# A change to a kernel

A Trainium2 kernel in raw Bass. Each change is traced through the code before it is run; then its result is given, and at the end why.

## The inputs

From the reference program:

~~~python
kernel_name = 'mk_xattn_ffn_d1_seqx_r2_d04c1f'
~~~

The reference program's inputs, by name, type and shape:

~~~text
x: float32 [8, 512, 512]
ctx_1024: float32 [8, 77, 512]
mask_BxSxS2_bk1: bool [8, 512, 77]
L0_xattn_W_merge: float32 [512, 512]
L0_xattn_b_merge: float32 [512]
L0_ffn_sim_matrix: float32 [512, 16]
L0_ffn_gates: float32 [16]
L0_ffn_q_proj: float32 [16, 512, 64]
L0_ffn_k_proj: float32 [16, 512, 64]
L0_ffn_v_proj: float32 [16, 512, 64]
L0_ffn_o_proj: float32 [16, 64, 512]
~~~

## The kernel

This version passes the check below. Parts that the changes do not touch are left out, as marked.

~~~python
from contextlib import ExitStack
import concourse.bass as bass
from concourse import mybir
ALU = mybir.AluOpType
ACT = mybir.ActivationFunctionType
AX = mybir.AxisListType
F32 = mybir.dt.float32
F32R = mybir.dt.float32r
U8 = mybir.dt.uint8
U32 = mybir.dt.uint32
P = 128
NEG_INF = -1.0e9
CAUSAL_FILL = -1.0e30
LN_EPS = 1e-5
NORM_FLOOR = 1e-12
HEAD_SCALE = 0.125
# ... lines 17 to 44 left out
GATES_1_SLOT, GATES_3_SLOT = 0, 1
ADD_AT = {0: (), 1: (0, 1), 2: (2,), 3: (3,), 4: (4,), 5: (5,), 6: (6,), 7: (7,)}
SUM_SLOT, NORM_SLOT, H_T_SLOT = 2, 4, 6
# ... lines 48 to 54 left out
SCORE_4_SLOT, ATT_4_SLOT = 3, 4
# ... lines 56 to 59 left out
class Seq:
# ... lines 61 to 65 left out
    def now(self):
        return self.base + self.k
# ... lines 68 to 79 left out
def cross_attention_then_experts_kernel(nc, x, x_t, ctx_in, mask, merge_t, bias, sim, gates, w_qkv, w_o, out):
    B, S, D = x.shape
    C = ctx_in.shape[1]
    E = sim.shape[1]
    DH = w_qkv.shape[2] // E // 3
    TILES = S // P
    KC = D // P
    Q3 = 3 * DH
# ... lines 88 to 92 left out
    N_TILES = B * TILES
# ... lines 94 to 99 left out
    with whole:
        def sb(name, shape, dt=F32):
            return whole.enter_context(nc.sbuf_tensor(name, shape, dt))
        def ps(name):
            return whole.enter_context(nc.psum_tensor(name, [P, 512], F32))
        def sem(name):
            return whole.enter_context(nc.semaphore(name))
# ... lines 107 to 138 left out
        neg_half = sb("neg_half", [P, TILES])
        eps = sb("eps", [P, 1])
# ... lines 141 to 144 left out
        room = sb("room", [P, C])
        att = pair("att", [P, TILES, CP])
        merge = pair("merge", [P, D])
# ... lines 148 to 155 left out
        X2 = sb("X2", [P, D])
        H = sb("H", [P, D])
        hT = [(sb(f"hT{p}_hi", [P, D], F32R), hT_lo_over[p]) for p in range(2)]
        acc = [sb(f"acc{k}", [P, Q3]) for k in range(2)]
        nat = [sb(f"nat{p}", [P, 5 * DH]) for p in range(2)]
        kT_lo = sb("kT_lo", [P, S], F32R)
        probs = [sb(f"probs{p}", [P, S]) for p in range(2)]
# ... lines 163 to 168 left out
        resid = [sb(f"resid{p}", [P, D]) for p in range(2)]
        RW = sb("RW", [P, TILES, E])
        stats = sb("b_stats", [P, 6])
        mv = sb("b_mv", [P, 2])
        pow_tmp = sb("pow_tmp", [P, 2])
        pow_out = [sb(f"pow_out{p}", [P, 2]) for p in range(2)]
# ... lines 175 to 180 left out
        top = sb("top", [P, 8])
        top_at = sb("top_at", [P, 8], U32)
        spare = sb("spare", [P, 2])
        gate_bias = sb("gate_bias", [P, 1])
# ... lines 185 to 190 stand in the diff
        x_first = [X2[:], resid[0][:], resid[1][:], spare_wo[:, 6, :], spare_wo[:, 5, :]]
        xt_first = [XT[0][:], XT[1][:], probs[0][:], probs[1][:], spare_wo[:, 4, :]]
        x_next, xt_next = spare_wo[:, 7, :], probs[0][:]
        merge_first = ([mixedT[n // 2][:, n % 2 * 2:n % 2 * 2 + 2, :].rearrange("p c l -> p (c l)") for n in range(4)],
# ... lines 195 to 202 left out
        psQ = [ps(f"psQ{k}") for k in range(4)]
# ... lines 204 to 232 left out
        ctx_raw_in, ctx_dumped, centred = sem("ctx_raw_in"), sem("ctx_dumped"), sem("centred")
        merge_in, G_part, G_hi, G_lo = sem("merge_in"), sem("G_part"), sem("G_hi"), sem("G_lo")
        cs_in, cs_hi, cs_lo = sem("cs_in"), sem("cs_hi"), sem("cs_lo")
# ... lines 236 to 242 stand in the diff
        qkv_summed, expert_added = sem("qkv_summed"), sem("expert_added")
        nat_ready = sem("nat_ready")
        v_hi, v_lo = sem("v_hi"), sem("v_lo")
# ... lines 246 to 248 left out
        mix_hi, mix_lo, mix_used = sem("mix_hi"), sem("mix_lo"), sem("mix_used")
        st_gates = sem("st_gates")
        spread_in, last_in = sem("spread_in"), [sem(f"last_in{u}") for u in range(4)]
        mix_made = sem("mix_made")
        even_projected, y_ready = sem("even_projected"), sem("y_ready")
        gate_in_ready, gate_exp_ready, rw_ready = sem("gate_in_ready"), sem("gate_exp_ready"), sem("rw_ready")
        own_done = sem("own_done")
        MOVES, HIS, OWN_STEPS = 24, 14, 4 * (3 + 5) + 4
        LOOP = B - 4
        PLACED = 32
        def bodies(eng, body, seqs):
            body(0, True, False)
            body(1, True, True)
            with eng.Fori(0, LOOP) as n:
# ... lines 263 to 270 left out
        def is_first(b):
            return isinstance(b, int) and b == 0
        def live(n, limit_n):
            return not isinstance(n, int) or n < limit_n
        def first_tile(b, j):
            return is_first(b) and j == 0
        def is_whole(t1):
            return isinstance(t1, int) and t1 < WHOLE
        def job_lists(k, b, qkv, lead):
            j, g = divmod(k, PAIRS)
            prepare = qkv and live(TILES * b + j + 1, N_TILES)
            cross = qkv and live(TILES * b + j + X1_LEAD, N_TILES)
            own = k >= LEAD
            return j, g, prepare, cross, (qkv if own else lead), (b if own else b - 1)
        def first_col(g):
            return E if g == 0 else 0
        def last_batch(ab):
            return isinstance(ab, int) and ab == B - 1
# ... lines 289 to 297 left out
        def bank_jobs(k, b, qkv, lead):
            j, g, prepare, cross, attn, ab = job_lists(k, b, qkv, lead)
            return (["probs"] * (attn and job(PROBS_T_AT, k, b) is not None)
                    + ["score"] * (is_first(b) and k == SCORE_4_SLOT)
                    + ["sum"] * (prepare and g == SUM_SLOT)
                    + ["score"] * (cross and g == X1_SCORE_SLOT and not first_tile(b, j))
                    + ["h"] * (prepare and g == H_T_SLOT)
                    + ["score"] * (first_tile(b, j) and g == H_T_SLOT)
                    + ["qk"] * (tile_copies(k, b, qkv, lead) is not None)
# ... lines 307 to 329 left out
        with nc.Block() as block:
            @block.sync
            def _(sp):
                moves = Seq()
                sp.dma_start(ctx_first[0], ctx_in[0]).then_inc(ld_ctx[0], 16)
                for n in range(TILES):
# ... lines 336 to 338 left out
                    if n == 1:
                        sp.dma_start(bias_f, bias).then_inc(ld_bias, 16)
                        sp.dma_start(sim_f, sim.rearrange("(c p) e -> p c e", p=P)).then_inc(ld_sim, 16)
                for n in range(TILES):
                    sp.dma_start(merge_raw[:, n, :], merge_t[:, n * D:(n + 1) * D]).then_inc(ld_merge[n], 16)
# ... lines 344 to 350 left out
                def keep_x2(t):
                    sp.wait_ge(stats_ready, t + 1)
                    sp.dma_start(row(x2_dram, t), X2[:]).then_inc(st_x2, 16)
                def load_x2(t):
                    sp.wait_ge(st_x2, 16 * t)
                    sp.wait_ge(h_ready, t)
                    sp.dma_start(X2[:], row(x, t)).then_inc(x2_in, 16)
                def load_x1(t1, q, h_moved):
                    sp.wait_ge(moved, h_moved)
                    sp.dma_start(H[:], row(x, t1)).then_inc(x1_in, 16)
# ... lines 361 to 368 left out
                def store_gates(b, h, gates_moved):
                    gate = gates_dram[bass.ds(b, 1), h].rearrange("a e l -> (a e) l")
                    sp.wait_ge(moved_lo, gates_moved)
# ... lines 372 to 419 left out
                def body(b, qkv, lead):
                    for k in range(SLOTS):
                        j, g, prepare, cross, attn, ab = job_lists(k, b, qkv, lead)
# ... lines 423 to 435 left out
                        if prepare and g == SUM_SLOT + 1:
# ... lines 437 to 442 left out
                        if prepare and g == NORM_SLOT + 1 and live(t + 2, N_TILES):
                            load_x2(t + 2)
                        if is_first(b) and qkv and k in WO_LOAD_AT:
# ... lines 446 to 448 left out
                        if is_first(b) and qkv and k == 9:
# ... lines 450 to 458 left out
                        if attn and job(STORE_Y_AT, k, b) is not None:
# ... lines 460 to 470 left out
            def _(pool):
# ... lines 472 to 475 left out
                pool.memset(neg_half[:], -0.5).then_inc(pool_init, 1)
                pool.memset(eps[:], LN_EPS).then_inc(pool_init, 1)
                pool.memset(half_e, -0.5).then_inc(pool_init, 1)
                pool.wait_ge(pool_init, 5)
                def limits(t1, q, p):
                    pool.drain()
                    pool.tensor_scalar(room[:], MASK[:, q, :], -1.0, -3.0e38, ALU.add, ALU.mult)
                    pool.drain()
                    pool.tensor_scalar(limit[p][:], room[:], NEG_INF, None, ALU.add).then_inc(limit_ready, 1)
                def x1_power(t1, p):
# ... lines 486 to 494 stand in the diff
                    pool.tensor_tensor(pow_out[p][:, 0:1], pow_tmp[:, 0:1], neg_half[:, 0:1], ALU.pow
                                       ).then_inc(pow_done, 1)
                    if padded:
                        pool.tensor_scalar(pow_tmp[:, 1:2], mv[:, 1:2], float(D), None, ALU.mult)
                    pool.drain()
                    for _ in range(2):
                        pool.tensor_tensor(pow_tmp[:, 1:2], pow_tmp[:, 1:2], pow_out[p][:, 0:1], ALU.mult)
                        pool.drain()
                    pool.tensor_scalar(pow_tmp[:, 1:2], pow_tmp[:, 1:2], NORM_FLOOR ** 2, None, ALU.max)
                    pool.drain()
                    pool.tensor_tensor(pow_out[p][:, 1:2], pow_tmp[:, 1:2], neg_half[:, 0:1], ALU.pow
                                       ).then_inc(norm_done, 1)
                pool.wait_ge(ld_mask, 16)
                for n in range(TILES):
                    if n >= 2:
                        pool.wait_ge(x1_max_ready, n - 1)
                    limits(n, n, n % 2)
                    x1_power(n, n % 2)
                    if n == 1:
                        pool.wait_ge(ld_sim, 16)
                        pool.tensor_tensor(sim_sq, sim_f, sim_f, ALU.mult)
                        for width in (2, 1):
                            pool.drain()
                            last = pool.tensor_tensor(sim_sq[:, 0:width, :], sim_sq[:, 0:width, :],
                                                      sim_sq[:, width:2 * width, :], ALU.add)
# ... lines 520 to 527 left out
                limits(TILES, TILES, 0)
                x1_power(TILES, 0)
                powers(0, 0, padded=True)
# ... lines 531 to 533 left out
                                   base=0, pattern=[[-1, P]], channel_multiplier=1).then_inc(pool_init, 1)
                def body(b, qkv, lead):
                    for k in range(SLOTS):
                        j, g, prepare, cross, attn, ab = job_lists(k, b, qkv, lead)
# ... lines 538 to 553 stand in the diff
                moves = Seq()
                def centre(src, dump, n):
                    act.activation(dump, src, ACT.Copy, scale=-1.0 / D, accum_out=ctx_mean[:, 0:1]).then_inc(ctx_dumped, 1)
                    act.wait_ge(ctx_dumped, n + 1)
                    act.activation(src, src, ACT.Identity, bias=ctx_mean[:, 0:1]).then_inc(centred, 1)
                def copy_whole_ctx():
                    for c in (0, 2):
                        act.wait_ge(moved, moves.step())
                        act.activation(ctx_f[0][:, c:c + 2, 0:C], ctx_bank(psT[moves.bank()]), ACT.Copy
                                       ).then_inc(moved_lo, 1)
                def copy_ctx(chunks=(0, 2), whole=None):
                    for c in chunks:
                        act.wait_ge(moved, moves.step())
                        if whole is not None:
                            act.activation(whole[:, c:c + 2, 0:C], ctx_bank(psT[moves.bank()]), ACT.Copy
                                           ).then_inc(whole_ctx, 1)
                        act.activation(ctxT[:, c:c + 2, 0, 0:C], ctx_bank(psT[moves.bank()]), ACT.Copy
                                       ).then_inc(moved_hi, 1)
                def copy_rows(p):
                    act.wait_ge(moved, moves.step())
                    act.activation(hT[p][0][:], psT[moves.bank()][:], ACT.Copy).then_inc(moved_hi, 1)
                def turned_high(t1, p):
                    act.wait_ge(xt_in, 16 * (t1 - X1_LEAD + 1))
                    act.activation(hT[p][0][:], XT[p][:], ACT.Copy).then_inc(xt_hi, 1)
                def x1_exp(t1, p):
                    act.wait_ge(x1_max_ready, t1 + 1)
                    act.activation(sc[p][:], sc[p][:], ACT.Exp, bias=x1_max[p][:, 0:1], accum_out=x1_sum[p][:]
                                   ).then_inc(x1_exp_done, 1)
                def x1_high(t1, q, p, batch):
                    act.wait_ge(x1_inv_ready, t1 + 1)
                    if q == 0 and not is_first(batch):
                        act.wait_ge(G_part, TILES * batch)
                    act.activation(att[0][:, q, 0:C], sc[p][:], ACT.Copy, scale=x1_inv[p][:, 0:1]).then_inc(att_hi, 1)
                def slice_high(t):
                    act.wait_ge(cs_in, 16 * (t + 1))
                    act.activation(cs[0][0:C, :], cs_raw[0:C, :], ACT.Copy).then_inc(cs_hi, 1)
                def w_high(g):
                    act.wait_ge(ld_w[g], 16)
                    act.activation(Wv[0][:, :, w_cols(g)], W_raw[:, :, w_cols(g)], ACT.Copy).then_inc(w_hi, 1)
                def merge_high(n):
                    act.wait_ge(ld_merge[n], 16)
                    act.activation(merge_first[0][n], merge_raw[:, n, :], ACT.Copy).then_inc(merge_hi, 1)
                def G_high(n):
                    act.wait_ge(G_part, TILES * (n + 1))
                    act.activation(G[0][0:C, :], psO[0:C, :], ACT.Copy).then_inc(G_hi, 1)
                def load_spread(b, h):
# ... lines 600 to 602 left out
                    if not is_first(b) or h:
# ... lines 604 to 615 left out
                act.activation(bias_hi, bias_f, ACT.Copy).then_inc(bias_made, 1)
# ... lines 617 to 633 left out
                act.activation(gate_e, gate_e, ACT.Exp, scale=-1.0).then_inc(gate_e_made, 1)
# ... lines 635 to 641 left out
                act.activation(simn[0], sim_f, ACT.Copy).then_inc(sim_hi, 1)
# ... lines 643 to 651 left out
                def body(b, qkv, lead):
                    for k in range(SLOTS):
                        j, g, prepare, cross, attn, ab = job_lists(k, b, qkv, lead)
                        t = TILES * b + j
                        t1, p1, q1 = t + X1_LEAD, (j + 1) % 2, (j + 1) % TILES
                        if qkv and is_first(b) and k == SCORE_4_SLOT:
                            moves.step()
                        if qkv and is_first(b) and k == PAIRS:
                            act.wait_ge(pool_init, 8)
                            act.activation(ident_r[:], ident[:], ACT.Copy).then_inc(const_ready, 1)
                            act.activation(causal_r[:], causal_f, ACT.Copy).then_inc(const_ready, 1)
                        if qkv and is_first(b) and k in WO_AT:
                            n = WO_AT[k]
                            act.wait_ge(ld_wo[2 * n // OC], 16)
                            act.activation(Wo[0][:, n, :], Wo_raw[:, n, :], ACT.Copy).then_inc(wo_hi, 1)
                        if qkv and k == SPREAD_SLOT:
                            load_spread(b, 0)
                        if attn and job(SCALE_AT, k, b) is not None:
                            i = job(SCALE_AT, k, b)
                            rows = probs[i % 2][:, 0:(i + 1) * P]
                            act.wait_ge(inv_made, TILES * ab + i + 1)
                            act.activation(rows, rows, ACT.Copy, scale=p_inv[i % 2][:, 0:1]).then_inc(probs_scaled, 1)
                        if attn and job(PROBS_T_AT, k, b) is not None:
                            i = job(PROBS_T_AT, k, b)
                            act.wait_ge(moved, moves.step())
                            if not is_first(ab) or i >= 2:
                                act.wait_ge(valued, 2 * ab + i // 2)
                            act.activation(keys_of(probsT[i // 2][0], i),
                                           psT[moves.bank()][:, 0:(i + 1) * P].rearrange("p (s l) -> p s l", l=P),
                                           ACT.Copy).then_inc(moved_hi, 1)
                        if cross and g == X1_HIGH_SLOT and not is_whole(t1):
# ... lines 683 to 694 stand in the diff
                            act.wait_ge(moved, moves.step())
                            if not isinstance(b, int) or bt >= 1:
                                act.wait_ge(scored, TILES * bt)
                                act.wait_ge(valued, 2 * bt)
                            src = psT[moves.bank()][:, 0:2 * P].rearrange("p (a s) -> p a s", a=2)
                            act.activation(qkT[:, :, i * P:(i + 1) * P], src, ACT.Copy).then_inc(moved_hi, 1)
                            act.activation(V[0][:, i, :, :], v_twice(i), ACT.Copy).then_inc(v_hi, 1)
                        if qkv and k in GATES_T_AT:
                            moves.step()
                        if qkv and k == CENTRE_AT and live(b + 2, B):
                            act.wait_ge(ctx_raw_in, 16 * (b + 1))
                            centre(ctx_raw[0:C, :], probs[0][0:C, :], b + 2)
# ... lines 707 to 710 left out
                        if attn and job(MIX_AT, k, b) is not None:
# ... lines 712 to 714 left out
                            if not isinstance(m, int) or m >= 2:
                                act.wait_ge(mix_used, m - 1)
                            act.activation(mixedT[0][:, 2 * (u % 2):2 * (u % 2) + 2, :], spread[:, 2 * u:2 * u + 2, :], ACT.Copy
                                           ).then_inc(mix_hi, 1)
                        if attn and job(SCORES_AT, k, b) is not None:
                            i = job(SCORES_AT, k, b)
                            act.wait_ge(neg_max_ready, TILES * ab + i + 1)
                            act.activation(probs[i % 2][:, 0:(i + 1) * P], score_bank(i, ab)[:, 0:(i + 1) * P], ACT.Exp,
                                           bias=neg_mx[i % 2][:, 1:2], scale=HEAD_SCALE,
                                           accum_out=p_sum[i % 2][:]).then_inc(exp_done, 1)
                        if attn and job(VALUES_AT, k, b) is not None:
                            h = job(VALUES_AT, k, b)
                            act.wait_ge(valued, 2 * ab + h + 1)
                            act.activation(attT[:], value_bank(h, ab)[:, 0:2 * P], ACT.Copy).then_inc(attT_out, 1)
                        if qkv and g == GATES_1_SLOT:
# ... lines 730 to 739 stand in the diff
                            x1_high(t1, q1, p1, b + (j + X1_LEAD) // TILES)
                        if qkv and g == SLICE_SLOT and live(t + 2, N_TILES):
                            slice_high(t + 2)
                bodies(act, body, [(moves, MOVES)])
            @block.vector
            def _(dve):
                own, moves, his = Seq(), Seq(), Seq()
                def link(ins):
                    ins.then_inc(own_done, 1)
                    dve.wait_ge(own_done, own.step())
                def lo(dst, cols, dst_hi, view=None):
                    moves.step()
                    bank = psT[moves.bank()]
                    src = bank[:, cols] if view is None else view(bank)
                    dve.wait_ge(moved_hi, his.step())
                    dve.tensor_tensor(dst, src, dst_hi.bitcast(F32), ALU.subtract).then_inc(moved_lo, 1)
                def low_rows(p):
                    lo(hT[p][1][:], slice(0, D), hT[p][0][:])
                def turned_low(t1, p):
                    dve.wait_ge(xt_hi, t1 - WHOLE + 1)
                    dve.tensor_tensor(hT[p][1][:], XT[p][:], hT[p][0][:].bitcast(F32), ALU.subtract).then_inc(xt_lo, 1)
# ... lines 761 to 763 left out
                def x1_moments(t1, p, tile):
                    dve.bn_stats(x1_stats[:], tile)
                    dve.drain()
                    dve.bn_aggr(x1_mv[:], x1_stats[:])
                    dve.drain()
                    if not isinstance(t1, int) or t1 >= 2:
                        dve.wait_ge(x1_scale_ready, t1 - 1)
                    dve.tensor_scalar(x1_var[p][:], x1_mv[:, 1:2], LN_EPS, float(D), ALU.add, ALU.mult
                                      ).then_inc(x1_var_ready, 1)
                def x1_limit(t1, p):
                    dve.wait_ge(moved, moves.step())
                    bank = psT[moves.bank()]
                    if is_whole(t1):
                        dve.wait_ge(x1_scale_ready, t1 + 1)
                        dve.wait_ge(limit_ready, t1 + 1)
                        dve.scalar_tensor_tensor(out=sc[p][:], in0=bank[:, 0:C], scalar=x1_scale[p][:, 0:1],
                                                 in1=limit[p][:], op0=ALU.mult, op1=ALU.min).then_inc(moved_lo, 1)
                    else:
                        dve.tensor_copy(sc[p][:], bank[:, CP:CP + C])
                        dve.drain()
                        dve.tensor_tensor(sc[p][:], bank[:, 0:C], sc[p][:], ALU.add).then_inc(moved_lo, 1)
                        dve.drain()
                        dve.wait_ge(x1_scale_ready, t1 + 1)
                        dve.wait_ge(limit_ready, t1 + 1)
                        dve.scalar_tensor_tensor(out=sc[p][:], in0=sc[p][:], scalar=x1_scale[p][:, 0:1],
                                                 in1=limit[p][:], op0=ALU.mult, op1=ALU.min)
                    dve.drain()
# ... lines 791 to 794 left out
                def x1_low(t1, q, p):
                    dve.wait_ge(att_hi, t1 + 1)
                    dve.scalar_tensor_tensor(out=att[1][:, q, 0:C], in0=sc[p][:], scalar=x1_inv[p][:, 0:1],
                                             in1=att[0][:, q, 0:C].bitcast(F32), op0=ALU.mult, op1=ALU.subtract
                                             ).then_inc(att_lo, 1)
                def slice_low(t):
                    dve.wait_ge(cs_hi, t + 1)
                    dve.tensor_tensor(cs[1][0:C, :], cs_raw[0:C, :], cs[0][0:C, :].bitcast(F32), ALU.subtract
                                      ).then_inc(cs_lo, 1)
                def w_low(g):
                    dve.wait_ge(w_hi, g + 1)
                    cols = w_cols(g)
                    dve.tensor_tensor(Wv[1][:, :, cols], W_raw[:, :, cols], Wv[0][:, :, cols].bitcast(F32),
                                      ALU.subtract).then_inc(w_lo, 1)
                def merge_low(n):
                    dve.wait_ge(merge_hi, n + 1)
                    dve.tensor_tensor(merge_first[1][n], merge_raw[:, n, :], merge_first[0][n].bitcast(F32), ALU.subtract
                                      ).then_inc(merge_lo, 1)
                def G_low(n):
                    dve.wait_ge(G_hi, n + 1)
                    dve.tensor_tensor(G[1][0:C, :], psO[0:C, :], G[0][0:C, :].bitcast(F32), ALU.subtract).then_inc(G_lo, 1)
                def add_x2(t):
                    n = moves.step()
                    dve.wait_ge(moved, n)
                    if t is not None:
                        dve.wait_ge(x2_in, 16 * t)
                    dve.tensor_tensor(X2[:], psT[moves.bank()][:], X2[:], ALU.add).then_inc(moved_lo, 1)
                    return n
                def row_stats(n, padded=False):
                    dve.wait_ge(moved_lo, n)
                    dve.bn_stats(stats[:], X2[:])
                    dve.drain()
                    last = dve.bn_aggr(mv[:], stats[:])
                    if padded:
# ... lines 829 to 838 stand in the diff
                                             in1=neg_sig[:], op0=ALU.mult, op1=ALU.add)
                    dve.drain()
                def gates_1(t):
                    link(dve.max(top[:], logit[:]))
                    dve.tensor_scalar(gate_bias[:], top[:, 0:1], -1.0, 0.0, ALU.mult, ALU.min).then_inc(gate_in_ready, 1)
                    dve.max_index(top_at[:], top[:], logit[:])
                    link(dve.tensor_scalar(none_open[:], top[:, 0:1], 0.0, -1.0, ALU.is_le, ALU.mult))
                    link(dve.tensor_scalar(spare[:], top_at[:, 0:2], -float(E), none_open[:, 0:1], ALU.add, ALU.mult))
                def gates_3(t, j):
                    dve.wait_ge(gate_exp_ready, t + 1)
                    link(dve.scalar_tensor_tensor(out=weight[:], in0=logit[:], scalar=0.0, in1=gate_exp[:],
                                                  op0=ALU.is_gt, op1=ALU.mult))
                    for n in range(2):
                        link(dve.scalar_tensor_tensor(out=weight[:], in0=rev[:], scalar=spare[:, n:n + 1], in1=weight[:],
                                                      op0=ALU.is_equal, op1=ALU.add))
                    link(dve.tensor_reduce(gate_sum[:], weight[:], AX.X, ALU.add))
                    link(dve.reciprocal(gate_inv[:], gate_sum[:]))
                    dve.tensor_scalar(RW[:, j, :], weight[:], gate_inv[:, 0:1], None, ALU.mult).then_inc(rw_ready, 1)
                def add_experts(b, j, g):
                    n = SLOTS * b + PAIRS * j + g
                    dve.wait_ge(qkv_summed, n + 1)
                    if g == 0:
                        dve.wait_ge(rw_ready, TILES * b + j + 1)
                    for e in range(2):
                        src = psQ[g % 4][:, first_col(g) + e * Q3:first_col(g) + (e + 1) * Q3]
                        w = RW[:, j, 2 * g + e:2 * g + e + 1]
                        if g == 0:
                            dve.tensor_scalar(acc[e][:], src, w, None, ALU.mult).then_inc(expert_added, 1)
                        else:
                            dve.wait_ge(expert_added, 2 * n + e - 1)
                            dve.scalar_tensor_tensor(out=acc[e][:], in0=src, scalar=w, in1=acc[e][:],
                                                     op0=ALU.mult, op1=ALU.add).then_inc(expert_added, 1)
                dve.memset(ctxT[:].bitcast(F32), 0.0)
                for part in range(2):
                    dve.memset(att[part][:].bitcast(F32), 0.0)
                dve.memset(cs[0][:].bitcast(F32), 1.0)
                dve.memset(cs[1][:].bitcast(F32), 0.0).then_inc(dve_init, 1)
                dve.wait_ge(pool_init, 5)
                dve.wait_ge(ld_x[0], 16)
# ... lines 878 to 883 left out
                dve.tensor_tensor(bias_lo, bias_f, bias_hi.bitcast(F32), ALU.subtract).then_inc(bias_made, 1)
# ... lines 885 to 908 left out
                link(dve.tensor_scalar(gate_e, gate_e, 1.0, None, ALU.add))
                link(dve.reciprocal(gate_e, gate_e))
                link(dve.tensor_scalar(neg_sig[:], gate_e, -1.0, None, ALU.mult))
                slice_low(0)
                G_low(0)
                dve.wait_ge(sim_rooted, 1)
                for c in range(KC):
                    last = dve.tensor_tensor(sim_f[:, c, :], sim_f[:, c, :], sim_rn, ALU.mult)
# ... lines 917 to 919 left out
                x2_moved = add_x2(None)
                row_stats(x2_moved, padded=True)
                dve.wait_ge(sim_hi, 1)
                dve.tensor_tensor(simn[1], sim_f, simn[0].bitcast(F32), ALU.subtract).then_inc(sim_lo, 1)
                low_ctx()
                normalise(0, 0)
                w_low(0)
# ... lines 927 to 933 stand in the diff
                        t = TILES * b + j
                        tp = j % 2
                        t1, p1, q1 = t + X1_LEAD, (j + 1) % 2, (j + 1) % TILES
                        if attn and job(INVERT_AT, k, b) is not None:
# ... lines 938 to 940 left out
                            if not isinstance(b, int) or a >= 2:
                                dve.wait_ge(probs_scaled, a - 1)
                            dve.reciprocal(p_inv[i % 2][:], p_sum[i % 2][:]).then_inc(inv_made, 1)
                        if qkv and g == GATES_1_SLOT:
                            dve.wait_ge(qkv_summed, SLOTS * b + k + 1)
                            read_logits(t, tp)
                            gates_1(t)
                        if qkv and g == GATES_3_SLOT:
# ... lines 949 to 963 stand in the diff
                            if g == ATT_4_SLOT + 1:
                                x1_low(TILES, 0, 0)
                            if g == ATT_4_SLOT + 2:
                                dve.wait_ge(x1_in, 32)
                                x1_moments(t1, p1, x_next)
                        if is_first(b) and qkv and k == PAIRS + 1:
                            x1_low(X1_LEAD, 1, 1)
                        if qkv and g == PAIRS - 1:
                            dve.wait_ge(expert_added, 2 * (SLOTS * b + k + 1))
                            qk_of = [a[:, 0:2 * DH].rearrange("p (a d) -> p a d", a=2).unsqueeze(2).broadcast_to(
                                [P, 2, 2, DH]) for a in acc]
                            dve.tensor_tensor(nat[tp][:, 0:4 * DH].rearrange("p (a r d) -> p a r d", a=2, r=2),
                                              qk_of[0], qk_of[1], ALU.add).then_inc(nat_ready, 1)
                            dve.tensor_tensor(nat[tp][:, 4 * DH:5 * DH], acc[0][:, 2 * DH:Q3], acc[1][:, 2 * DH:Q3],
                                              ALU.add).then_inc(nat_ready, 1)
                        if qkv and is_first(b) and k in WO_AT:
                            n = WO_AT[k]
                            dve.wait_ge(wo_hi, n + 1)
                            dve.tensor_tensor(Wo[1][:, n, :], Wo_raw[:, n, :], Wo[0][:, n, :].bitcast(F32),
                                              ALU.subtract).then_inc(wo_lo, 1)
                        if attn and job(Y_AT, k, b) is not None:
# ... lines 985 to 991 left out
                            dve.tensor_tensor(resid[i % 2][:], project_banks(i // 2, ab)[i % 2][:], resid[i % 2][:], ALU.add
                                              ).then_inc(y_ready, 1)
                        if attn and job(SCORES_AT, k, b) is not None:
# ... lines 995 to 998 left out
                            dve.tensor_scalar(neg_mx[i % 2][:, 1:2], neg_mx[i % 2][:, 0:1], HEAD_SCALE, None, ALU.mult
                                              ).then_inc(neg_max_ready, 1)
                        if attn and job(PROBS_T_AT, k, b) is not None:
                            i = job(PROBS_T_AT, k, b)
                            lo(keys_of(probsT[i // 2][1], i), None, keys_of(probsT[i // 2][0], i),
                               lambda bank: bank[:, 0:(i + 1) * P].rearrange("p (s l) -> p s l", l=P))
                        if cross and g == X1_HIGH_SLOT and not is_whole(t1):
# ... lines 1006 to 1011 stand in the diff
                            low_rows((j + 1) % 2)
                        n = tile_copies(k, b, qkv, lead)
                        if n is not None:
# ... lines 1015 to 1018 left out
                            dve.tensor_tensor(kT_lo[:, cols], psT[moves.bank()][:, P:2 * P],
                                              qkT[:, 1, cols].bitcast(F32), ALU.subtract)
                            dve.tensor_tensor(qkT[DH:P, 0, cols], psT[moves.bank()][DH:P, 0:P],
                                              qkT[DH:P, 0, cols].bitcast(F32), ALU.subtract).then_inc(moved_lo, 1)
                            dve.wait_ge(v_hi, TILES * bt + n + 1)
                            dve.tensor_tensor(V[1][:, n, :, :], v_twice(n), V[0][:, n, :, :].bitcast(F32),
                                              ALU.subtract).then_inc(v_lo, 1)
                        if qkv and k in GATES_T_AT:
                            n = 2 * b + GATES_T_AT[k]
                            dve.wait_ge(moved, moves.step())
                            if not is_first(b) or GATES_T_AT[k]:
                                dve.wait_ge(st_gates, 16 * n)
                            dve.tensor_copy(gatesT[:], psT[moves.bank()][0:E, 0:2 * P]).then_inc(moved_lo, 1)
# ... lines 1032 to 1035 left out
                        if attn and job(MIX_LO_AT, k, b) is not None:
                            h, u = job(MIX_LO_AT, k, b)
                            dve.wait_ge(mix_hi, 2 * TILES * ab + 4 * h + u + 1)
                            dve.tensor_tensor(mixedT[1][:, 2 * (u % 2):2 * (u % 2) + 2, :], spread[:, 2 * u:2 * u + 2, :],
                                              mixedT[0][:, 2 * (u % 2):2 * (u % 2) + 2, :].bitcast(F32), ALU.subtract
                                              ).then_inc(mix_lo, 1)
                        if attn and job(MIX_AT, k, b) is not None:
# ... lines 1043 to 1045 left out
                            else:
                                dve.wait_ge(spread_in, 32 * (2 * ab + h + 1))
                            dve.wait_ge(attT_out, 2 * ab + h + 1)
                            pair_of = spread[:, 2 * u:2 * u + 2, :]
# ... lines 1050 to 1063 stand in the diff
                            slice_low(t + 2)
                bodies(dve, body, [(own, OWN_STEPS), (moves, MOVES), (his, HIS)])
            @block.tensor
            def _(pe):
                moves, his = Seq(), Seq()
                def next_bank(ready, value, has_high=True):
# ... lines 1070 to 1072 left out
                    if not isinstance(n, int) or n >= 3:
                        pe.wait_ge(moved_lo, n - 2)
# ... lines 1075 to 1081 left out
                def move_ctx(tile, n, chunks=(0, 2)):
                    for c in chunks:
                        bank = ctx_bank(next_bank(centred, n + 1, has_high=not (isinstance(n, int) and n == 0)))
# ... lines 1085 to 1096 left out
                def x1_whole_score(n):
# ... lines 1098 to 1103 left out
                    if n == 0:
                        pe.wait_ge(moved_lo, 2)
# ... lines 1106 to 1122 left out
                def keep_busy(turns):
                    for _ in range(turns):
                        pe.transpose(psQ[3][:, 0:P], ident[:], ident[:])
# ... lines 1126 to 1143 left out
                move_rows(H, h_ready, 1)
                keep_busy(BUSY["rows"])
                since_h, since_qk = [0], [0]
                def body(b, qkv, lead):
                    qk_moved = {2: moves.now() - since_qk[0]}
                    probs_moved = {}
                    for k in range(SLOTS):
                        j, g, prepare, cross, attn, ab = job_lists(k, b, qkv, lead)
                        t = TILES * b + j
                        tp = j % 2
                        if qkv:
                            n = SLOTS * b + k
                            if k == 0:
                                pe.wait_ge(moved_lo, moves.now() - since_h[0])
                            elif g == 0:
                                pe.wait_ge(moved_lo, h_moved)
                            if is_first(b) and k == 0:
                                pe.wait_ge(sim_lo, 1)
                            if is_first(b) and k < PAIRS:
                                pe.wait_ge(w_lo, k + 1)
                            if not isinstance(b, int) or n >= 4:
                                pe.wait_ge(expert_added, 2 * (n - 3))
                            for c in range(KC):
                                for m, (a, w) in enumerate(products(hT[tp], Wv)):
                                    last = pe.matmul(psQ[g % 4][:, 0:first_col(g) + PW], a[:, c * P:(c + 1) * P],
                                                     w[:, c, E + g * PW - first_col(g):E + (g + 1) * PW],
                                                     start=(c == 0 and m == 0), stop=(c == KC - 1 and m == 2))
                            last.then_inc(qkv_summed, 1)
                        if attn and job(PROBS_T_AT, k, b) is not None:
                            i = job(PROBS_T_AT, k, b)
                            bank = next_bank(probs_scaled, TILES * ab + i + 1)
                            for s in range(i + 1):
                                last = pe.transpose(bank[:, s * P:(s + 1) * P], probs[i % 2][:, s * P:(s + 1) * P],
                                                    ident[:])
                            last.then_inc(moved, 1)
                            probs_moved[i] = moves.now()
                        if qkv and is_first(b) and k == SCORE_4_SLOT:
                            x1_whole_score(TILES)
                        if prepare and g == SUM_SLOT:
                            sum_x2(t + 1, b + (j + 1) // TILES)
                        if cross and g == X1_SCORE_SLOT and not first_tile(b, j):
                            x1_score(t + X1_LEAD, (j + 1) % 2)
                        if prepare and g == H_T_SLOT:
                            move_rows(H, h_ready, t + 2)
                            h_moved, h_count = moves.now(), moves.k
                        if first_tile(b, j) and g == H_T_SLOT:
                            x1_whole_score(X1_LEAD)
                        i = tile_copies(k, b, qkv, lead)
                        if i is not None:
# ... lines 1193 to 1197 left out
                            qk_moved[i], qk_count = moves.now(), moves.k
                        if qkv and k in GATES_T_AT:
                            h = GATES_T_AT[k]
                            bank = next_bank(rw_ready, TILES * b + 2 * h + 2, has_high=False)
                            for s in range(2):
                                last = pe.transpose(bank[0:E, place(s)], RW[:, 2 * h + s, :], ident[:])
# ... lines 1204 to 1206 left out
                        if attn and job(SCORES_AT, k, b) is not None:
# ... lines 1208 to 1210 left out
                            elif last_batch(ab) and i == 3:
                                pass
                            elif i % 2 == 1:
                                pe.wait_ge(exp_done, TILES * ab + i)
                            elif i == 2 or not is_first(ab):
                                pe.wait_ge(y_ready, TILES * ab + i)
                            pe.wait_ge(moved_lo, qk_moved[i])
# ... lines 1218 to 1228 left out
                        if attn and job(VALUES_AT, k, b) is not None:
                            h = job(VALUES_AT, k, b)
                            pe.wait_ge(exp_done, TILES * ab + 2 * h + 2)
                            pe.wait_ge(moved_lo, probs_moved[2 * h + 1])
# ... lines 1233 to 1250 left out
                        if attn and job(PROJECT_AT, k, b) is not None:
                            h, u, parts = job(PROJECT_AT, k, b)
                            h2 = 2 * ab + h
                            if u == 0 and parts[0] == 0:
                                pe.wait_ge(wo_lo, OC)
                                pe.wait_ge(attT_out, h2 + 1)
                                if h == 0:
                                    pe.wait_ge(G_lo, min(ab + 2, B) if isinstance(ab, int) else ab + 2)
# ... lines 1259 to 1277 left out
def kernel(x, ctx_1024, mask_BxSxS2_bk1, L0_xattn_W_merge, L0_xattn_b_merge, L0_ffn_sim_matrix, L0_ffn_gates,
# ... lines 1279 to 1283 left out
    E, D, DH = L0_ffn_q_proj.shape
# ... lines 1285 to 1287 left out
    qkv = _np.stack([_np.asarray(w) for w in (L0_ffn_q_proj, L0_ffn_k_proj, L0_ffn_v_proj)], 2)
# ... lines 1289 to 1312 left out
~~~

## The check

Each version is built for the chip and then run in the instruction-level simulator with its race detector on. The run must end, and the outputs must be finite and agree with the reference within bounds. A version can fail by a data race, a semaphore race, a deadlock, NaN or inf, wrong values, a read of memory that it has not written, or a refusal by the build. The simulator fills memory that was never written with NaN and refuses most reads of bytes that still belong to an earlier tile.

## Change 1, to the kernel above

~~~diff
--- before.py
+++ after.py
@@ -185,6 +185,8 @@
         none_open = sb("none_open", [P, 1])
         gate_sum = sb("gate_sum", [P, 1])
         gate_inv = sb("gate_inv", [P, 1])
+        row_mean = sb("row_mean", [P, 1])
+        row_sum = sb("row_sum", [P, 1])
         ctx_first = [spare_wo[0:C, n, :] for n in range(2)]
         centre_dump = spare_wo[0:C, 2, :]
         bias_f, bias_lo, bias_hi = spare_wo[0:1, 3, :], merge[1][0:1, :], kT_lo[0:1, :]
@@ -236,7 +238,7 @@
         x2_in, st_x2 = sem("x2_in"), sem("st_x2")
         res_in = [sem(f"res_in{p}") for p in range(2)]
         y_out = [sem(f"y_out{p}") for p in range(2)]
-        stats_ready = sem("stats_ready")
+        stats_ready, mean_made = sem("stats_ready"), sem("mean_made")
         pow_done, norm_done = sem("pow_done"), sem("norm_done")
         h_ready = sem("h_ready")
         moved, moved_hi, moved_lo = sem("moved"), sem("moved_hi"), sem("moved_lo")
@@ -486,9 +488,14 @@
                     pool.wait_ge(x1_var_ready, t1 + 1)
                     pool.tensor_tensor(x1_scale[p][:], x1_var[p][:], neg_half[:, 0:1], ALU.pow
                                        ).then_inc(x1_scale_ready, 1)
-                def powers(t, p, padded=False):
+                def powers(t, p, padded=False, squares=False):
                     pool.wait_ge(stats_ready, t + 1)
-                    if not padded:
+                    if squares:
+                        pool.drain()
+                        pool.tensor_scalar(pow_tmp[:, 0:1], row_sum[:], 1.0 / D, LN_EPS, ALU.mult, ALU.add)
+                        pool.tensor_scalar(pow_tmp[:, 1:2], row_sum[:], 1.0, None, ALU.mult)
+                        pool.drain()
+                    elif not padded:
                         pool.tensor_tensor(pow_tmp[:, 0:1], mv[:, 1:2], eps[:], ALU.add)
                         pool.tensor_scalar(pow_tmp[:, 1:2], mv[:, 1:2], float(D), None, ALU.mult)
                         pool.drain()
@@ -538,16 +545,13 @@
                         t = TILES * b + j
                         t1, p1 = t + X1_LEAD, (j + 1) % 2
                         if prepare and g == SUM_SLOT:
-                            powers(t + 1, (j + 1) % 2, padded=first_tile(b, j))
+                            powers(t + 1, (j + 1) % 2, squares=first_tile(b, j))
                         if cross and g == X1_MOMENTS_SLOT:
                             pool.wait_ge(x1_in, 32 * (t1 - X1_LEAD + 1))
                             pool.wait_ge(x1_max_ready, t1 - 1)
-                            if first_tile(b, j):
-                                limits(t1, (j + 1) % TILES, p1)
-                                x1_power(t1, p1)
-                            else:
-                                x1_power(t1, p1)
-                                limits(t1, (j + 1) % TILES, p1)
+                            pool.tensor_tensor(room[:, 0:1], neg_half[:, 0:1], eps[:], ALU.add)
+                            limits(t1, (j + 1) % TILES, p1)
+                            x1_power(t1, p1)
                 bodies(pool, body, [])
             @block.scalar
             def _(act):
@@ -683,12 +687,20 @@
                             turned_high(t1, p1)
                         if prepare and g == SUM_SLOT:
                             moves.step()
+                        if first_tile(b, j) and g == SUM_SLOT:
+                            act.wait_ge(moved_lo, moves.now())
+                            act.activation(probs[1][:], X2[:], ACT.Copy, scale=-1.0 / D, accum_out=row_mean[:]
+                                           ).then_inc(mean_made, 1)
+                            act.wait_ge(mean_made, 1)
+                            act.activation(probs[1][:], X2[:], ACT.Square, bias=row_mean[:, 0:1], accum_out=row_sum[:]
+                                           ).then_inc(stats_ready, 1)
                         if cross and g == X1_SCORE_SLOT and not first_tile(b, j):
                             moves.step()
                         if prepare and g == H_T_SLOT:
                             copy_rows((j + 1) % 2)
                         if first_tile(b, j) and g == H_T_SLOT:
                             moves.step()
+                            x1_high(TILES, 0, 0, 1)
                         i = tile_copies(k, b, qkv, lead)
                         if i is not None:
                             bt = b - 1 if k <= LATE_QK else b
@@ -730,10 +742,13 @@
                             act.wait_ge(gate_in_ready, t + 1)
                             act.activation(gate_exp[:], logit[:], ACT.Exp, bias=gate_bias[:, 0:1]
                                            ).then_inc(gate_exp_ready, 1)
+                        if first_tile(b, j) and g == GATES_3_SLOT:
+                            act.wait_ge(rw_ready, 1)
+                            for e in range(2):
+                                act.activation(acc[e][:], psQ[0][:, first_col(0) + e * Q3:first_col(0) + (e + 1) * Q3],
+                                               ACT.Copy, scale=RW[:, 0, e:e + 1]).then_inc(expert_added, 1)
                         if qkv and is_first(b) and k == SCORE_4_SLOT:
                             x1_exp(TILES, 0)
-                        if qkv and is_first(b) and k == ATT_4_SLOT:
-                            x1_high(TILES, 0, 0, 1)
                         if cross and g == (PAIRS - 1 if first_tile(b, j) else X1_SCORE_SLOT):
                             x1_exp(t1, p1)
                         if cross and g == (PAIRS - 1 if first_tile(b, j) else X1_INV_SLOT):
@@ -829,10 +844,10 @@
                         dve.drain()
                         last = dve.tensor_scalar(pow_tmp[:, 0:1], mv[:, 1:2], LN_EPS, None, ALU.add)
                     last.then_inc(stats_ready, 1)
-                def normalise(t, p):
+                def normalise(t, p, neg_mean=None):
                     dve.wait_ge(pow_done, t + 1)
-                    dve.tensor_scalar(H[:], X2[:], mv[:, 0:1], pow_out[p][:, 0:1], ALU.subtract, ALU.mult
-                                      ).then_inc(h_ready, 1)
+                    mean, op = (mv[:, 0:1], ALU.subtract) if neg_mean is None else (neg_mean, ALU.add)
+                    dve.tensor_scalar(H[:], X2[:], mean, pow_out[p][:, 0:1], op, ALU.mult).then_inc(h_ready, 1)
                 def read_logits(t, p):
                     dve.wait_ge(norm_done, t + 1)
                     dve.scalar_tensor_tensor(out=logit[:], in0=psQ[0][:, 0:E], scalar=pow_out[p][:, 1:2],
@@ -927,7 +942,6 @@
                 low_rows(0)
                 for g in range(1, 4):
                     w_low(g)
-                slice_low(1)
                 def body(b, qkv, lead):
                     for k in range(SLOTS):
                         j, g, prepare, cross, attn, ab = job_lists(k, b, qkv, lead)
@@ -949,15 +963,20 @@
                             gates_3(t, j)
                         if first_tile(b, j) and g == PAIRS - 1:
                             x1_limit(t1, p1)
+                        if first_tile(b, j) and g < 2:
+                            w_low(g + 4)
+                        if first_tile(b, j) and g == 1:
+                            slice_low(1)
                         for n in ADD_AT[g] if qkv else []:
-                            add_experts(b, j, n)
+                            if not (first_tile(b, j) and n == 0):
+                                add_experts(b, j, n)
                         if first_tile(b, j):
-                            if g < 3:
+                            if g == 2:
                                 w_low(g + 4)
                             if g == SCORE_4_SLOT:
-                                normalise(1, 1)
                                 x1_limit(TILES, 0)
                                 w_low(PAIRS - 1)
+                                normalise(1, 1, row_mean[:, 0:1])
                             if g == ATT_4_SLOT:
                                 x1_invert(TILES, 0)
                                 low_rows(1)
@@ -1006,6 +1025,8 @@
                             turned_low(t1, p1)
                         if prepare and g == SUM_SLOT:
                             x2_moved = add_x2(t + 1)
+                        if prepare and g == NORM_SLOT and not first_tile(b, j):
+                            normalise(t + 1, 1 - tp)
                         if cross and g == X1_SCORE_SLOT and not first_tile(b, j):
                             x1_limit(t1, p1)
                         if prepare and g == H_T_SLOT and not first_tile(b, j):
@@ -1050,14 +1071,13 @@
                             dve.tensor_tensor(pair_of, pair_of, attT[:].unsqueeze(1).broadcast_to([P, 2, 2 * P]), ALU.mult
                                               ).then_inc(mix_made, 1)
                         if prepare and g == SUM_SLOT:
-                            row_stats(x2_moved, padded=first_tile(b, j))
+                            if not first_tile(b, j):
+                                row_stats(x2_moved)
                         if cross and g == X1_MOMENTS_SLOT and not first_tile(b, j):
                             dve.wait_ge(x1_in, 32 * (t + 1))
                             x1_moments(t1, p1, H[:])
                         if cross and g == (PAIRS - 1 if first_tile(b, j) else X1_INV_SLOT):
                             x1_invert(t1, p1)
-                        if prepare and g == NORM_SLOT and not first_tile(b, j):
-                            normalise(t + 1, 1 - tp)
                         if cross and g == X1_LOW_SLOT and not first_tile(b, j):
                             x1_low(t1, q1, p1)
                         if qkv and g == SLICE_SLOT and live(t + 2, N_TILES):
~~~

### Trace

1. The hunks in order.
- New SBUF `row_mean`, `row_sum`, each [P,1].
- New semaphore `mean_made`.
- Pool `powers` gains `squares`, reading `row_sum` into `pow_tmp`.
- Pool body: tile 1 uses `squares`. At X1_MOMENTS_SLOT there is a write of `room[:, 0:1]`, then `limits` before `x1_power` always.
- ACT, slot 2 of the first tile: Copy and Square over `X2` into `probs[1]`, with `mean_made` and `stats_ready`. `x1_high(TILES,0,0,1)` moves from slot 4 to slot 6.
- ACT, slot 1 of the first tile: two scaled copies from `psQ[0]` into `acc[0]` and `acc[1]`, each incrementing `expert_added`.
- DVE: `normalise` takes a negative mean, and `slice_low(1)` moves into slot 1. `w_low(4)` and `w_low(5)` move ahead of the adds, and the n == 0 add is skipped. `normalise` for later tiles moves earlier, and `row_stats` is skipped for the first tile.

2. Are the tile-1 statistics right? Copy with `scale=-1.0 / D` accumulates the negative mean. `act.wait_ge(mean_made, 1)` stands before Square reads it as bias. Square accumulates sum (x-mean)^2. Pool forms sum/D + LN_EPS in column 0 and the raw sum in column 1, which equals variance times D as in the other branch. `normalise` uses ALU.add with the negative mean. The values agree.

3. Who orders `row_sum` and `row_mean`? Square increments `stats_ready` to 2, and Pool waits `t + 1` = 2. DVE waits `pow_done` 2, which follows Pool, which follows ACT. ACT's `act.wait_ge(moved_lo, moves.now())` covers `add_x2(1)`. `load_x2` waits `h_ready`, so `X2` survives until both readers finish. The next `stats_ready` increment comes from DVE for tile 2, whose sum needs `x2_in`, which follows `h_ready` 2. That handover is ordered.

4. Is `probs[1]` free as a dump at slot 2? It was `xt_first[3]`, for a prologue score. The fourth prologue score and its use are in lines left out. `x_next` and `xt_next` use `spare_wo` and `probs[0]`, so the printed part shows no clash.

5. Can moving `x1_high(TILES)` to ACT slot 6 hang DVE? DVE slot 4 does `x1_invert(TILES, 0)` and then `low_rows(1)`, which waits `moved_hi` from ACT's `copy_rows(1)` at slot 6. So DVE slot 4 already waits on ACT slot 6. `x1_high` follows `copy_rows` there, needing `x1_inv_ready` 5 (issued by DVE before `low_rows`) and `G_part` 4. `G_high(0)` waits for the same count 4, and `slice_low(0)` and `G_low(0)` stand in DVE's prologue. DVE slot 5 `x1_low(TILES, 0, 0)` then waits `att_hi` 5, which comes. No cycle here.

6. Pool: `room[:, 0:1]` is written, then `limits` starts with `pool.drain()` and rewrites all of `room`. `neg_half` and `eps` are [P,1] fp32 SBUF operands. `limits` writes `limit[p]` after `x1_max_ready` t1-1. DVE waits both scale and limit, so their order is free.

7. `slice_low(1)` in slot 1 waits `cs_hi` 2. It comes before the adds of n 0 and 1, and PE's slot 0 product does not need it. The PE consumers of `cs_lo` are left out. `w_low` keeps the order 4, 5, 6, 7, while PE waits `w_lo` k+1, so at k=4 it needs 5. This is satisfied earlier than before.

8. The ACT copies: `wait_ge(rw_ready, 1)` follows DVE's `gates_3(0, 0)` in slot 1, whose inputs come from `qkv_summed` 1 through `read_logits`. `gate_exp_ready` 1 comes from ACT slot 0, before. So RW and `psQ[0]` are ready, and ACT may read PSUM with an SBUF scale.

9. What does `expert_added` now count? Before, DVE alone incremented it in queue order: n=0,e=0 gives 1, n=0,e=1 gives 2, n=1,e=0 gives 3. Now ACT issues A0 (acc[0]) and A1 (acc[1]), and DVE issues D0, D1 for n=1. DVE, g=1: `dve.wait_ge(expert_added, 2 * n + e - 1)` is 1 for e=0 and 2 for e=1. Only A0 can give the 1, so D0 is rightly ordered after `acc[0]`. D0 then increments. For e=1 the value 2 can be A0+A1 or A0+D0. In the second case D1 reads `acc[1]` before A1 has written it.

10. Does another DVE wait close this? Between `gates_3` and the add stand `w_low(5)` waiting `w_hi` 6, `slice_low(1)` waiting `cs_hi` 2, and `wait_ge(qkv_summed, 2)`. None names A1. `w_hi` and `cs_hi` increments are not printed after the new copies in ACT's body: the printed slot 1 has no `w_high`, and `slice_high(t + 2)` gives `cs_hi` 3. `qkv_summed` 2 is PE's slot 1 product, needing no `expert_added`. `g == 0` alone carries the `rw_ready` wait, and that is DVE's own semaphore anyway. Nothing orders D0's increment against A1.

11. PE at n=4: `pe.wait_ge(expert_added, 2 * (n - 3))` is 2, guarding `psQ[0]`. A0+D0 meets it as well, while A1 may still read `psQ[0]`. The Trainium skill's PSUM page says a TensorE write beside a ScalarE read in one bank and quadrant is a collision; and since A0+A1 and A0+D0 both meet it, this wait is ambiguous too.

12. Would timing hide it? `w_low(5)` over four chunks of a few hundred columns and `slice_low(1)` probably outlast the two ACT copies, so values may come out right in a run. That is duration, not order: two engines increment one semaphore unordered, and waits at 2 lie between.

13. Weighing: the statistics, the moved `x1_high` and the Pool reorder are closed by their waits. The remaining fault is `expert_added`, whose threshold 2 different increments can meet on DVE and on PE. A detector of ambiguous waits should report it first. The unordered `acc[1]` or `psQ[0]` access is the same fault seen as a data race. The forecast is a semaphore race.

Verdict before the run: it fails with a semaphore race (chance of passing: 12 in 100).

### Result

The version failed with a semaphore race.

~~~text
SemaphoreRace: DVE (I-2191) waits for semaphore $188 expert_added >= 2, which can be met by Activation (I-1231) (incremented it to 2) and also by DVE (I-2189) (incremented it to 3): on hardware the wait may pass after either.
~~~

## Trying a fix

Step 9 found this fault: the DVE wait I-2191 for `expert_added` >= 2 can be met by Activation I-1231 or by DVE I-2189. A repair must hold the first DVE add until both ACT copies count; that also settles the PE wait of step 11.

~~~diff
--- before.py
+++ after.py
@@ -881,5 +881,5 @@
                             dve.tensor_scalar(acc[e][:], src, w, None, ALU.mult).then_inc(expert_added, 1)
                         else:
-                            dve.wait_ge(expert_added, 2 * n + e - 1)
+                            dve.wait_ge(expert_added, 2 * n if first_tile(b, j) and g == 1 else 2 * n + e - 1)
                             dve.scalar_tensor_tensor(out=acc[e][:], in0=src, scalar=w, in1=acc[e][:],
                                                      op0=ALU.mult, op1=ALU.add).then_inc(expert_added, 1)
~~~

DVE now waits for 2 before its first add, and only the two ACT copies can supply that count. DVE's first increment is therefore ordered after both, so the waits at 2 on DVE and PE are safe. The copies wait for `rw_ready`, which precedes this wait, so no cycle arises. Totals are unchanged. The main risk is a fault hidden behind the first, such as the earlier `normalise` over `H`, whose neighbouring slots are partly left out. Chance of passing: 77 in 100.

The patched version passed the check.

The run confirms that the first DVE add's wait for 2 removes the semaphore race and that no second fault shows; the patched version was not run on a chip. It cures the fault, giving up only the overlap of that add with the second ACT copy. "must hold the first DVE add" is too strong: a separate semaphore for the copies, with the thresholds on `expert_added` and PE's guard of `psQ[0]` rewritten to suit, could also do. The forecast's worry over `normalise` and `H` rested on left-out lines.

## Why change 1 failed

Where every increment is 1, as here, an increment that a wait did not count is safe only when it is ordered after the wait or after the increments that the wait counted; the copy into `acc[1]` and the e = 0 add were ordered neither way. Before the change DVE's own queue gave every increment, so 2 meant both products. On a chip DVE could read `acc[1]` unwritten, and PE, as far as the printed lines show, could refill `psQ[0]` under ACT's read, a collision by the PSUM page.

The trace in hindsight. The forecast was right. Step 9 decided it, and step 11's ambiguous PE wait hung on the same missing order: the patched version leaves PE's line as it was, and its 2 now means both copies. Step 12's timing guess fits the run, where Activation made 2 and DVE then 3; its chunk widths are not printed. Step 7 says "before the adds of n 0 and 1"; `ADD_AT` gives (0, 1) there, but n 0 is skipped in the first tile, so only the add of n 1 follows. Step 4, on `probs[1]`, and the consumers in step 7 rested on left-out lines; the patched version keeps those edits, which clears them for the check only.

To carry over. When work moves to another engine but keeps incrementing a counting semaphore that the old engine also increments, list for each wait on that semaphore, on every engine, which sets of increments can reach its threshold. An increment outside the intended set is safe if it is ordered after the wait or after that set; where every increment is 1, one ordered after neither races.
